# A change to a kernel

A Trainium2 kernel in Tile for eight cores. Each change is traced through the code before it is run; then its result is given, and at the end why.

## The inputs

From the reference program:

~~~python
kernel_name = 'mk_seq_postln_d1_jaxref_r8_d86d16'
_drawn_inputs = setup_float32
def setup_float32(seed: int=0):
    np.random.seed(seed)
    _w = jnp.asarray
    def _L0_attn_setup():
        import jax, jax.numpy as jnp
        import numpy as np
        B, S, D_IN, D_H = (8, 512, 128, 128)
        def _uniform(k, shape, bound):
            return jax.random.uniform(k, shape, jnp.float32, -bound, bound)
        def log_g(v):
            return jnp.where(v >= 0, jnp.log(jnp.where(v >= 0, v + 0.5, 1.0)), -jax.nn.softplus(-v))
        key = jax.random.key(0)
        ks = jax.random.split(key, 5)
        stdv = 1.0 / np.sqrt(D_IN)
        x = jax.random.normal(ks[0], (B, S, D_IN), jnp.float32)
        Wz = _uniform(ks[1], (D_H, D_IN), stdv)
        bz = _uniform(ks[2], (D_H,), stdv)
        Wh = _uniform(ks[3], (D_H, D_IN), stdv)
        bh = _uniform(ks[4], (D_H,), stdv)
        return {'x': x, 'Wz': Wz, 'bz': bz, 'Wh': Wh, 'bh': bh}
    _L0_attn_in = _L0_attn_setup()
    def _L0_ffn_setup():
        import jax, jax.numpy as jnp
        import numpy as np
        B, T, E, C, H, G = (2, 256, 8, 128, 256, 16)
        key = jax.random.key(0)
        ks = jax.random.split(key, 7)
        return {'hidden_states': jax.random.normal(ks[0], (B, T, C), jnp.float32), 'w_red': jax.random.normal(ks[1], (C, G), jnp.float32) * 0.02, 'wg': jax.random.normal(ks[2], (E, G), jnp.float32), 'W1': jax.random.normal(ks[3], (E, C, H), jnp.float32) * 0.02, 'b1': jax.random.normal(ks[4], (E, H), jnp.float32) * 0.02, 'W2': jax.random.normal(ks[5], (E, H, C), jnp.float32) * 0.02, 'b2': jax.random.normal(ks[6], (E, C), jnp.float32) * 0.02}
    _L0_ffn_in = _L0_ffn_setup()
    _d = {'L0_attn_x': _L0_attn_in['x'], 'L0_attn_Wz': _L0_attn_in['Wz'], 'L0_attn_bz': _L0_attn_in['bz'], 'L0_attn_Wh': _L0_attn_in['Wh'], 'L0_attn_bh': _L0_attn_in['bh'], 'L0_ffn_w_red': _L0_ffn_in['w_red'], 'L0_ffn_wg': _L0_ffn_in['wg'], 'L0_ffn_W1': _L0_ffn_in['W1'], 'L0_ffn_b1': _L0_ffn_in['b1'], 'L0_ffn_W2': _L0_ffn_in['W2'], 'L0_ffn_b2': _L0_ffn_in['b2']}
    _x0 = _d['L0_attn_x']
    _d['L0_attn_x'] = jax.random.normal(jax.random.fold_in(jax.random.key(0), 1), (8, 512, 128), dtype=_x0.dtype)
    del _x0
    return _d
def setup_float32(seed=0):
    import zlib
    import numpy as np
    out = dict(_drawn_inputs(seed))
    spreads = {}
    factors = {'L0_attn_bz': 8.0,
     'L0_ffn_w_red': 8.0,
     'L0_ffn_wg': 8.0,
     'L0_ffn_W1': 8.0,
     'L0_ffn_b1': 8.0,
     'L0_ffn_W2': 8.0,
     'L0_ffn_b2': 8.0}
    for name, (base, spread) in spreads.items():
        noise = np.random.default_rng([zlib.crc32(name.encode()), seed]).standard_normal(out[name].shape)
        drawn = base * np.exp(spread * noise) if base else spread * noise
        out[name] = jnp.asarray(drawn.astype(out[name].dtype))
    for name, factor in factors.items():
        out[name] = (out[name] * factor).astype(out[name].dtype)
    return out
def setup_inputs():
    return {k: jnp.asarray(v).astype(jnp.bfloat16) for k, v in setup_float32(0).items()}
~~~

## The kernel

This version passes the check below.

~~~python
from concourse import mybir
F32 = mybir.dt.float32
BF16 = mybir.dt.bfloat16
U32 = mybir.dt.uint32
ALU = mybir.AluOpType
ACTF = mybir.ActivationFunctionType
AX = mybir.AxisListType
EPS = 1e-5
BIG = 1e30
def input_shard_spec():
    return {"L0_attn_x": (("core_a", "core_b", "hbm"), None, None)}
def kernel(tc, ins, outs):
    nc = tc.nc
    x = ins["L0_attn_x"]
    Wz, bz, Wh, bh = (ins["L0_attn_" + k] for k in ("Wz", "bz", "Wh", "bh"))
    w_red, wg, W1, b1, W2, b2 = (
        ins["L0_ffn_" + k] for k in ("w_red", "wg", "W1", "b1", "W2", "b2")
    )
    out = outs[0]
    with tc.sbuf_pool(name="sb", bufs=1) as sb, tc.psum_pool(name="ps", bufs=1) as ps:
        xin = sb.tile([128, 2, 2, 128], BF16, name="xin")
        xr = x[0, :, :].rearrange("(h p j) c -> h p j c", h=2, j=2)
        wzh = sb.tile([128, 2, 128], BF16, name="wzh")
        bias = sb.tile([128, 2], BF16, name="bias")
        wred = sb.tile([128, 16], BF16, name="wred")
        wgs = sb.tile([8, 16], BF16, name="wgs")
        w1 = sb.tile([128, 8, 128, 2], BF16, name="w1")
        w2 = sb.tile([128, 8, 2, 128], BF16, name="w2")
        b1s = sb.tile([8, 256], BF16, name="b1s")
        b2s = sb.tile([8, 128], BF16, name="b2s")
        nc.sync.dma_start(out=xin[:, 0], in_=xr[0])
        nc.scalar.dma_start(out=wzh[:, 0], in_=Wz[:, :])
        nc.scalar.dma_start(out=wzh[:, 1], in_=Wh[:, :])
        nc.sync.dma_start(out=xin[:, 1], in_=xr[1])
        nc.gpsimd.dma_start(out=bias[:, 0:1], in_=bz[:].rearrange("(p o) -> p o", o=1))
        nc.gpsimd.dma_start(out=bias[:, 1:2], in_=bh[:].rearrange("(p o) -> p o", o=1))
        nc.sync.dma_start(out=wgs[:], in_=wg[:, :])
        nc.sync.dma_start(out=wred[:], in_=w_red[:, :])
        nc.sync.dma_start(
            out=w1[:].rearrange("c e q k -> c e (q k)"), in_=W1[:, :, :].rearrange("e c h -> c e h")
        )
        nc.sync.dma_start(
            out=w2[:].rearrange("q e k c -> q e (k c)"),
            in_=W2[:, :, :].rearrange("e (q k) c -> q e (k c)", k=2),
        )
        nc.gpsimd.dma_start(out=b1s[:], in_=b1[:, :])
        nc.gpsimd.dma_start(out=b2s[:], in_=b2[:, :])
        ident = sb.tile([128, 128], BF16, name="ident")
        nc.vector.memset(ident[:], 1.0)
        nc.gpsimd.affine_select(
            out=ident[:], in_=ident[:], compare_op=ALU.is_equal, fill=0.0, base=0,
            pattern=[[-1, 128]], channel_multiplier=1,
        )
        identf = sb.tile([8, 8], F32, name="identf")
        nc.vector.tensor_copy(identf[:], ident[0:8, 0:8])
        iota8 = sb.tile([128, 8], F32, name="iota8")
        nc.gpsimd.iota(iota8[:], pattern=[[1, 8]], base=0, channel_multiplier=0,
                       allow_small_or_imprecise_dtypes=True)
        cb = sb.tile([128, 152], BF16, name="cb")
        nc.vector.tensor_scalar(cb[:, 0:128], ident[:], -1.0 / 128, None, ALU.add)
        cf = sb.tile([128, 136], F32, name="cf")
        nc.vector.tensor_scalar(cf[:, 0:128], cb[:, 0:128], 0.25, None, ALU.mult)
        mhalf = sb.tile([128, 2], F32, name="mhalf")
        nc.vector.memset(mhalf[:], -0.5)
        onehot = sb.tile([128, 4, 128], BF16, name="onehot")
        nc.gpsimd.memset(onehot[:], 0.0)
        b1a = sb.tile([128, 4, 128, 2], BF16, name="b1a")
        nc.gpsimd.memset(b1a[:], 0.0)
        b2a = sb.tile([128, 2, 128], BF16, name="b2a")
        nc.gpsimd.memset(b2a[:], 0.0)
        bsc = sb.tile([128, 3], F32, name="bsc")
        nc.vector.tensor_scalar(bsc[:, 0:2], bias[:], 0.5, None, ALU.mult)
        nc.vector.tensor_scalar(bsc[:, 2:3], bias[:, 1:2], 2.0, None, ALU.mult)
        pw = ps.tile([128, 2, 128], BF16, name="pw", tag="m", bufs=2)
        nc.tensor.transpose(pw[:, 0], wzh[:, 0], ident[:])
        nc.tensor.transpose(pw[:, 1], wzh[:, 1], ident[:])
        wT = sb.tile([128, 2, 128], BF16, name="wT")
        nc.vector.tensor_copy(wT[:, 0], pw[:, 0])
        nc.vector.tensor_scalar(wT[:, 1], pw[:, 1], 2.0, None, ALU.mult)
        xT = sb.tile([128, 2, 128, 2], BF16, name="xT")
        H = sb.tile([128, 2, 128, 2], F32, name="H")
        def front(h):
            px = ps.tile([128, 2, 128], BF16, name=f"px{h}", tag="m", bufs=2)
            for j in range(2):
                nc.tensor.transpose(px[:, j], xin[:, h, j], ident[:])
            nc.vector.tensor_copy(xT[:, h], px[:].rearrange("d j p -> d p j"))
            kp = ps.tile([128, 2, 256], F32, name=f"kp{h}", tag="m", bufs=2)
            rhs = xT[:, h].rearrange("d p j -> d (p j)")
            nc.tensor.matmul(kp[:, 0], lhsT=wT[:, 0], rhs=rhs, start=True, stop=True)
            nc.tensor.matmul(kp[:, 1], lhsT=wT[:, 1], rhs=rhs, start=True, stop=True)
            t = sb.tile([128, 256], F32, name=f"t{h}")
            t2 = sb.tile([128, 256], F32, name=f"t2{h}")
            u = sb.tile([128, 256], F32, name=f"u{h}")
            a = sb.tile([128, 256], F32, name=f"a{h}")
            tp = sb.tile([128, 256], F32, name=f"tp{h}")
            b = sb.tile([128, 256], F32, name=f"b{h}")
            nc.scalar.activation(t2[:], kp[:, 1], ACTF.Tanh, bias=bsc[:, 1:2], scale=0.25)
            nc.scalar.activation(t[:], kp[:, 0], ACTF.Tanh, bias=bsc[:, 0:1], scale=0.5)
            nc.vector.scalar_tensor_tensor(u[:], kp[:, 1], bsc[:, 2:3], t2[:], ALU.add, ALU.max)
            nc.vector.tensor_scalar(a[:], t[:], -0.5, 0.5, ALU.mult, ALU.add)
            nc.vector.tensor_scalar(tp[:], t[:], 1.0, None, ALU.add)
            nc.vector.scalar_tensor_tensor(b[:], u[:], 1.0, tp[:], ALU.add, ALU.mult)
            init = 2.0 if h == 0 else H[:, 0, 127, 1:2]
            nc.vector.tensor_tensor_scan(
                H[:, h].rearrange("d p j -> d (p j)"), a[:], b[:], init, ALU.mult, ALU.add
            )
        def router_weights():
            sq = sb.tile([8, 16], F32, name="wgsq")
            ssq = sb.tile([8, 1], F32, name="wgssq")
            nc.vector.tensor_tensor(sq[:], wgs[:], wgs[:], ALU.mult)
            nc.vector.tensor_reduce(ssq[:], sq[:], AX.X, ALU.add)
            nc.vector.tensor_scalar(ssq[:], ssq[:], 1e-8, None, ALU.max)
            inv = sb.tile([8, 1], F32, name="wginv")
            nc.gpsimd.tensor_tensor(inv[:], ssq[:], mhalf[0:8, 0:1], ALU.pow)
            wgn = sb.tile([8, 16], F32, name="wgn")
            nc.vector.tensor_scalar(wgn[:], wgs[:], inv[:, 0:1], None, ALU.mult)
            pg = ps.tile([16, 8], F32, name="pg", tag="m", bufs=2)
            nc.tensor.transpose(pg[:], wgn[:], identf[:])
            wgT = sb.tile([16, 8], F32, name="wgT")
            nc.vector.tensor_copy(wgT[:], pg[:])
            pr = ps.tile([16, 128], F32, name="pr", tag="m", bufs=2)
            nc.tensor.matmul(pr[:], lhsT=wred[:], rhs=cb[:, 0:128], start=True, stop=True)
            wrT = sb.tile([16, 128], F32, name="wrT")
            nc.vector.tensor_copy(wrT[:], pr[:])
            pwr = ps.tile([128, 8], F32, name="pwr", tag="m", bufs=2)
            nc.tensor.matmul(pwr[:], lhsT=wrT[:], rhs=wgT[:], start=True, stop=True)
            nc.vector.tensor_scalar(cf[:, 128:136], pwr[:], 0.25, None, ALU.mult)
            r1 = sb.tile([128, 8], F32, name="r1")
            r2 = sb.tile([128, 8], F32, name="r2")
            nc.vector.tensor_copy(cb[:, 128:136], pwr[:])
            nc.vector.tensor_tensor(r1[:], pwr[:], cb[:, 128:136], ALU.subtract)
            nc.vector.tensor_copy(cb[:, 136:144], r1[:])
            nc.vector.tensor_tensor(r2[:], r1[:], cb[:, 136:144], ALU.subtract)
            nc.vector.tensor_copy(cb[:, 144:152], r2[:])
        def expert_bias():
            mp = sb.tile([8, 4], F32, name="mp")
            nb = sb.tile([8, 4], F32, name="nb")
            ms = sb.tile([8, 2], F32, name="ms")
            nc.vector.tensor_tensor(mp[:], ident[0:8, 0:4], ident[0:8, 4:8], ALU.add)
            nc.vector.tensor_scalar(nb[:], mp[:], -1.0, BIG, ALU.add, ALU.mult)
            nc.vector.tensor_reduce(ms[:], identf[:].rearrange("e (s p) -> e s p", s=2), AX.X, ALU.add)
            for p in range(4):
                nc.vector.tensor_scalar(
                    b1a[0:8, p].rearrange("e q k -> e (q k)"), b1s[:],
                    mp[:, p : p + 1], nb[:, p : p + 1], ALU.mult, ALU.add,
                )
            for s in range(2):
                nc.vector.tensor_scalar(b2a[0:8, s], b2s[:], ms[:, s : s + 1], None, ALU.mult)
        every = [sb.tile([128, 8, 256], BF16, name=f"every{h}") for h in range(2)]
        ots = []
        def back(h):
            psy = ps.tile([128, 2, 136], F32, name=f"psy{h}", tag="m", bufs=2)
            ssq = sb.tile([128, 2], F32, name=f"ssq{h}")
            junk = sb.tile([128, 2, 128], F32, name=f"junk{h}")
            rstd = sb.tile([128, 2], F32, name=f"rstd{h}")
            mx = sb.tile([128, 2, 8], F32, name=f"mx{h}")
            ix = sb.tile([128, 2, 8], U32, name=f"ix{h}")
            m = sb.tile([128, 2, 2], F32, name=f"msk{h}")
            D = sb.tile([128, 2, 2, 128], BF16, name=f"D{h}")
            x1 = sb.tile([128, 2, 128], BF16, name=f"x1{h}")
            for j in range(2):
                y = psy[:, j]
                nc.tensor.matmul(y, lhsT=H[:, h, :, j], rhs=cf[:], start=True, stop=False)
                xl = xT[:, h, :, j]
                nc.tensor.matmul(y, lhsT=xl, rhs=cb[:, 0:136], start=False, stop=False)
                nc.tensor.matmul(psy[:, j, 128:136], lhsT=xl, rhs=cb[:, 136:144], start=False, stop=False)
                nc.tensor.matmul(psy[:, j, 128:136], lhsT=xl, rhs=cb[:, 144:152], start=False, stop=True)
            for j in range(2):
                nc.scalar.activation(
                    junk[:, j], psy[:, j, 0:128], ACTF.Square, scale=128.0 ** -0.5,
                    accum_out=ssq[:, j : j + 1],
                )
            nc.vector.tensor_scalar(rstd[:], ssq[:], EPS, None, ALU.add)
            nc.gpsimd.tensor_tensor(rstd[:], rstd[:], mhalf[:], ALU.pow)
            for j in range(2):
                lg = psy[:, j, 128:136]
                nc.vector.max(mx[:, j], lg)
                nc.vector.max_index(ix[:, j], mx[:, j], lg)
                nc.vector.tensor_scalar(m[:, j, 0:1], ix[:, j, 0:1], 4.0, None, ALU.is_lt)
                nc.vector.tensor_scalar(m[:, j, 1:2], ix[:, j, 0:1], 4.0, None, ALU.is_ge)
                nc.vector.tensor_scalar(onehot[:, 2 * h + j, 0:8], iota8[:], ix[:, j, 0:1], None, ALU.is_equal)
                for s in range(2):
                    nc.vector.tensor_scalar(D[:, j, s], ident[:], m[:, j, s : s + 1], None, ALU.mult)
            for j in range(2):
                nc.vector.tensor_scalar(x1[:, j], psy[:, j, 0:128], rstd[:, j : j + 1], None, ALU.mult)
            nh = sb.tile([128, 2], F32, name=f"nh{h}")
            bi = sb.tile([128, 2], F32, name=f"bi{h}")
            th = sb.tile([128, 2, 8], F32, name=f"th{h}")
            sr = sb.tile([128, 2], F32, name=f"sr{h}")
            w = sb.tile([128, 2, 2], F32, name=f"w{h}")
            nc.vector.tensor_scalar(nh[:], rstd[:], -0.5, None, ALU.mult)
            nc.vector.scalar_tensor_tensor(bi[:], mx[:, :, 0], -1.0, nh[:], ALU.mult, ALU.mult)
            for j in range(2):
                nc.scalar.activation(th[:, j], psy[:, j, 128:136], ACTF.Tanh,
                                     bias=bi[:, j : j + 1], scale=nh[:, j : j + 1])
            nc.vector.tensor_scalar(th[:], th[:], 1.0, None, ALU.add)
            nc.vector.reciprocal(th[:], th[:])
            nc.vector.tensor_reduce(sr[:], th[:], AX.X, ALU.add)
            nc.vector.tensor_scalar(sr[:], sr[:], 2.0, -8.0, ALU.mult, ALU.add)
            nc.vector.reciprocal(sr[:], sr[:])
            for j in range(2):
                nc.vector.tensor_scalar(w[:, j], m[:, j], sr[:, j : j + 1], None, ALU.mult)
            psx = ps.tile([128, 2, 2, 128], F32, name=f"psx{h}", tag="m", bufs=2)
            pso = ps.tile([128, 2, 128], F32, name=f"pso{h}", tag="m", bufs=2)
            xm = sb.tile([128, 2, 256], BF16, name=f"xm{h}")
            oh = sb.tile([128, 256], BF16, name=f"oh{h}")
            for j in range(2):
                nc.tensor.matmul(pso[:, j], lhsT=onehot[:, 2 * h + j], rhs=ident[:], start=True, stop=True)
            nc.scalar.copy(oh[:], pso[:].rearrange("e j t -> e (j t)"))
            for j in range(2):
                nc.tensor.matmul(psx[:, j], lhsT=x1[:, j], rhs=D[:, j].rearrange("t s u -> t (s u)"),
                                 start=True, stop=True)
            nc.vector.tensor_copy(xm[:, 0].rearrange("c (j t) -> c j t", j=2), psx[:, :, 0])
            nc.scalar.copy(xm[:, 1].rearrange("c (j t) -> c j t", j=2), psx[:, :, 1])
            gh = sb.tile([128, 8, 256], BF16, name=f"gh{h}")
            for q in range(2):
                p1 = ps.tile([128, 4, 256], F32, name=f"p1{h}{q}", tag="p1", bufs=2)
                for i in range(4):
                    p, k = 2 * q + i // 2, i % 2
                    nc.tensor.matmul(p1[:, i], lhsT=b1a[:, p, :, k], rhs=oh[:], start=True, stop=False)
                    nc.tensor.matmul(p1[:, i], lhsT=w1[:, p, :, k], rhs=xm[:, 0], start=False, stop=False)
                    nc.tensor.matmul(p1[:, i], lhsT=w1[:, 4 + p, :, k], rhs=xm[:, 1], start=False, stop=True)
                nc.scalar.activation(
                    gh[:, 4 * q : 4 * q + 4].rearrange("a i t -> a (i t)"),
                    p1[:].rearrange("a i t -> a (i t)"), ACTF.Gelu,
                )
            z = sb.tile([128, 2, 128], F32, name=f"z{h}")
            mv = sb.tile([128, 2, 2], F32, name=f"mv{h}")
            st = sb.tile([128, 2, 6], F32, name=f"st{h}")
            r2 = sb.tile([128, 2], F32, name=f"rs2{h}")
            ot = sb.tile([128, 256], BF16, name=f"ot{h}")
            for j in range(2):
                p2 = ps.tile([128, 2, 128], F32, name=f"p2{h}{j}", tag="p2", bufs=2)
                js = slice(j * 128, (j + 1) * 128)
                nc.tensor.matmul(p2[:], lhsT=oh[:, js], rhs=b2a[:], start=True, stop=False)
                for i in range(8):
                    p, k = i // 2, i % 2
                    nc.tensor.matmul(p2[:], lhsT=gh[:, i, js], rhs=w2[:, p::4, k, :],
                                     start=False, stop=(i == 7))
                nc.vector.scalar_tensor_tensor(z[:, j], p2[:, 0], w[:, j, 0:1], x1[:, j], ALU.mult, ALU.add)
                nc.vector.scalar_tensor_tensor(z[:, j], p2[:, 1], w[:, j, 1:2], z[:, j], ALU.mult, ALU.add)
                nc.vector.bn_stats(st[:, j], z[:, j])
                nc.vector.bn_aggr(mv[:, j], st[:, j])
            nc.vector.tensor_scalar(r2[:], mv[:, :, 1], EPS, None, ALU.add)
            nc.gpsimd.tensor_tensor(r2[:], r2[:], mhalf[:], ALU.pow)
            for j in range(2):
                nc.vector.tensor_scalar(ot[:, j * 128 : (j + 1) * 128], z[:, j], mv[:, j, 0:1],
                                        r2[:, j : j + 1], ALU.subtract, ALU.mult)
            ots.append(ot)
        front(0)
        router_weights()
        front(1)
        expert_bias()
        outr = out[:, :, :].rearrange("r (h p j) c -> h p r (j c)", h=2, j=2)
        with tc.collective(
            replica_groups=[list(range(8))], shared_outs=[every[0][:], every[1][:]], sems=2
        ) as cc:
            for h in range(2):
                back(h)
                cc.remote_dma_broadcast_einops(
                    every[h][:], ots[h][:], remote_sem=cc.sems[h], repeat="R p f -> S p R f"
                )
                cc.wait_inc(cc.sems[h], 16, acquire=[every[h][:]])
                nc.sync.dma_start(out=outr[h], in_=every[h][:])
~~~

## The check

Each version is built for the chip and then run in the instruction-level simulator with its race detector on. The run must end, and the outputs must be finite and agree with the reference within bounds. A version can fail by a data race, a semaphore race, a deadlock, NaN or inf, wrong values, a read of memory that it has not written, or a refusal by the build. The simulator fills memory that was never written with NaN and refuses most reads of bytes that still belong to an earlier tile. Tile gives a tile its slot at its first write; tiles of one tag take their slots in the order in which the code first writes them, while other ready work may be reordered; a deadlock over slots is found when the kernel is built.

## Change 1, to the kernel above

~~~diff
--- before.py
+++ after.py
@@ -11,13 +11,20 @@
     return {"L0_attn_x": (("core_a", "core_b", "hbm"), None, None)}
 def kernel(tc, ins, outs):
     nc = tc.nc
+    V, A, G, P = nc.vector, nc.scalar, nc.gpsimd, nc.tensor
     x = ins["L0_attn_x"]
     Wz, bz, Wh, bh = (ins["L0_attn_" + k] for k in ("Wz", "bz", "Wh", "bh"))
     w_red, wg, W1, b1, W2, b2 = (
         ins["L0_ffn_" + k] for k in ("w_red", "wg", "W1", "b1", "W2", "b2")
     )
     out = outs[0]
-    with tc.sbuf_pool(name="sb", bufs=1) as sb, tc.psum_pool(name="ps", bufs=1) as ps:
+    with (
+        tc.sbuf_pool(name="sb", bufs=1) as sb,
+        tc.psum_pool(name="ps", bufs=1) as ps,
+        tc.manual_schedule(),
+    ):
+        def bank(tag, shape, dt, name):
+            return ps.tile(shape, dt, name=name, tag=tag, bufs=1)
         xin = sb.tile([128, 2, 2, 128], BF16, name="xin")
         xr = x[0, :, :].rearrange("(h p j) c -> h p j c", h=2, j=2)
         wzh = sb.tile([128, 2, 128], BF16, name="wzh")
@@ -29,236 +36,290 @@
         b1s = sb.tile([8, 256], BF16, name="b1s")
         b2s = sb.tile([8, 128], BF16, name="b2s")
         nc.sync.dma_start(out=xin[:, 0], in_=xr[0])
-        nc.scalar.dma_start(out=wzh[:, 0], in_=Wz[:, :])
-        nc.scalar.dma_start(out=wzh[:, 1], in_=Wh[:, :])
+        A.dma_start(out=bias[:, 0:1], in_=bz[:].rearrange("(p o) -> p o", o=1))
+        nc.sync.dma_start(out=wzh[:, 1], in_=Wh[:, :])
+        nc.sync.dma_start(out=wzh[:, 0], in_=Wz[:, :])
+        A.dma_start(out=bias[:, 1:2], in_=bh[:].rearrange("(p o) -> p o", o=1))
         nc.sync.dma_start(out=xin[:, 1], in_=xr[1])
-        nc.gpsimd.dma_start(out=bias[:, 0:1], in_=bz[:].rearrange("(p o) -> p o", o=1))
-        nc.gpsimd.dma_start(out=bias[:, 1:2], in_=bh[:].rearrange("(p o) -> p o", o=1))
         nc.sync.dma_start(out=wgs[:], in_=wg[:, :])
         nc.sync.dma_start(out=wred[:], in_=w_red[:, :])
+        nc.sync.dma_start(out=b1s[:], in_=b1[:, :])
         nc.sync.dma_start(
             out=w1[:].rearrange("c e q k -> c e (q k)"), in_=W1[:, :, :].rearrange("e c h -> c e h")
         )
+        nc.sync.dma_start(out=b2s[:], in_=b2[:, :])
         nc.sync.dma_start(
             out=w2[:].rearrange("q e k c -> q e (k c)"),
             in_=W2[:, :, :].rearrange("e (q k) c -> q e (k c)", k=2),
         )
-        nc.gpsimd.dma_start(out=b1s[:], in_=b1[:, :])
-        nc.gpsimd.dma_start(out=b2s[:], in_=b2[:, :])
         ident = sb.tile([128, 128], BF16, name="ident")
-        nc.vector.memset(ident[:], 1.0)
-        nc.gpsimd.affine_select(
+        G.memset(ident[:], 1.0)
+        G.affine_select(
             out=ident[:], in_=ident[:], compare_op=ALU.is_equal, fill=0.0, base=0,
             pattern=[[-1, 128]], channel_multiplier=1,
         )
+        iota8 = sb.tile([128, 8], F32, name="iota8")
+        G.iota(iota8[:], pattern=[[1, 8]], base=0, channel_multiplier=0,
+               allow_small_or_imprecise_dtypes=True)
         identf = sb.tile([8, 8], F32, name="identf")
-        nc.vector.tensor_copy(identf[:], ident[0:8, 0:8])
-        iota8 = sb.tile([128, 8], F32, name="iota8")
-        nc.gpsimd.iota(iota8[:], pattern=[[1, 8]], base=0, channel_multiplier=0,
-                       allow_small_or_imprecise_dtypes=True)
+        G.tensor_copy(identf[:], ident[0:8, 0:8])
+        b1a = sb.tile([128, 4, 128, 2], BF16, name="b1a")
+        b2a = sb.tile([128, 2, 128], BF16, name="b2a")
+        onehot = sb.tile([128, 4, 128], BF16, name="onehot")
+        mhalf = sb.tile([128, 2], F32, name="mhalf")
+        G.memset(mhalf[:], -0.5)
+        warm = sb.tile([128, 1], F32, name="warm")
+        V.memset(warm[:], 0.0)
+        A.activation(warm[:], warm[:], ACTF.Sigmoid)
+        V.memset(onehot[:], 0.0)
+        V.memset(b1a[:], 0.0)
+        V.memset(b2a[:], 0.0)
         cb = sb.tile([128, 152], BF16, name="cb")
-        nc.vector.tensor_scalar(cb[:, 0:128], ident[:], -1.0 / 128, None, ALU.add)
+        V.tensor_scalar(cb[:, 0:128], ident[:], -1.0 / 128, None, ALU.add)
         cf = sb.tile([128, 136], F32, name="cf")
-        nc.vector.tensor_scalar(cf[:, 0:128], cb[:, 0:128], 0.25, None, ALU.mult)
-        mhalf = sb.tile([128, 2], F32, name="mhalf")
-        nc.vector.memset(mhalf[:], -0.5)
-        onehot = sb.tile([128, 4, 128], BF16, name="onehot")
-        nc.gpsimd.memset(onehot[:], 0.0)
-        b1a = sb.tile([128, 4, 128, 2], BF16, name="b1a")
-        nc.gpsimd.memset(b1a[:], 0.0)
-        b2a = sb.tile([128, 2, 128], BF16, name="b2a")
-        nc.gpsimd.memset(b2a[:], 0.0)
-        bsc = sb.tile([128, 3], F32, name="bsc")
-        nc.vector.tensor_scalar(bsc[:, 0:2], bias[:], 0.5, None, ALU.mult)
-        nc.vector.tensor_scalar(bsc[:, 2:3], bias[:, 1:2], 2.0, None, ALU.mult)
-        pw = ps.tile([128, 2, 128], BF16, name="pw", tag="m", bufs=2)
-        nc.tensor.transpose(pw[:, 0], wzh[:, 0], ident[:])
-        nc.tensor.transpose(pw[:, 1], wzh[:, 1], ident[:])
-        wT = sb.tile([128, 2, 128], BF16, name="wT")
-        nc.vector.tensor_copy(wT[:, 0], pw[:, 0])
-        nc.vector.tensor_scalar(wT[:, 1], pw[:, 1], 2.0, None, ALU.mult)
+        V.tensor_copy(cf[:, 0:128], cb[:, 0:128])
         xT = sb.tile([128, 2, 128, 2], BF16, name="xT")
         H = sb.tile([128, 2, 128, 2], F32, name="H")
-        def front(h):
-            px = ps.tile([128, 2, 128], BF16, name=f"px{h}", tag="m", bufs=2)
-            for j in range(2):
-                nc.tensor.transpose(px[:, j], xin[:, h, j], ident[:])
-            nc.vector.tensor_copy(xT[:, h], px[:].rearrange("d j p -> d p j"))
-            kp = ps.tile([128, 2, 256], F32, name=f"kp{h}", tag="m", bufs=2)
+        bsc = sb.tile([128, 4], F32, name="bsc")
+        wT = sb.tile([128, 2, 128], BF16, name="wT")
+        kps = [None, None]
+        def xpose(h):
+            px = bank(f"b{h}", [128, 2, 128], BF16, f"px{h}")
+            for j in range(2):
+                P.transpose(px[:, j], xin[:, h, j], ident[:])
+            V.tensor_copy(xT[:, h], px[:].rearrange("d j p -> d p j"))
+        def proj(h):
+            kp = bank(f"p1{h}", [128, 4, 256], F32, f"kp{h}")
+            kps[h] = kp
             rhs = xT[:, h].rearrange("d p j -> d (p j)")
-            nc.tensor.matmul(kp[:, 0], lhsT=wT[:, 0], rhs=rhs, start=True, stop=True)
-            nc.tensor.matmul(kp[:, 1], lhsT=wT[:, 1], rhs=rhs, start=True, stop=True)
-            t = sb.tile([128, 256], F32, name=f"t{h}")
-            t2 = sb.tile([128, 256], F32, name=f"t2{h}")
-            u = sb.tile([128, 256], F32, name=f"u{h}")
-            a = sb.tile([128, 256], F32, name=f"a{h}")
-            tp = sb.tile([128, 256], F32, name=f"tp{h}")
-            b = sb.tile([128, 256], F32, name=f"b{h}")
-            nc.scalar.activation(t2[:], kp[:, 1], ACTF.Tanh, bias=bsc[:, 1:2], scale=0.25)
-            nc.scalar.activation(t[:], kp[:, 0], ACTF.Tanh, bias=bsc[:, 0:1], scale=0.5)
-            nc.vector.scalar_tensor_tensor(u[:], kp[:, 1], bsc[:, 2:3], t2[:], ALU.add, ALU.max)
-            nc.vector.tensor_scalar(a[:], t[:], -0.5, 0.5, ALU.mult, ALU.add)
-            nc.vector.tensor_scalar(tp[:], t[:], 1.0, None, ALU.add)
-            nc.vector.scalar_tensor_tensor(b[:], u[:], 1.0, tp[:], ALU.add, ALU.mult)
-            init = 2.0 if h == 0 else H[:, 0, 127, 1:2]
-            nc.vector.tensor_tensor_scan(
+            P.matmul(kp[:, 2], lhsT=wT[:, 1], rhs=rhs, start=True, stop=True)
+            P.matmul(kp[:, 0], lhsT=wT[:, 0], rhs=rhs, start=True, stop=True)
+        gate = {}
+        def gates(h):
+            kp = kps[h]
+            sg = sb.tile([128, 256], F32, name=f"sg{h}")
+            z = sb.tile([128, 256], F32, name=f"zz{h}")
+            a = sb.tile([128, 256], F32, name=f"aa{h}")
+            g = sb.tile([128, 256], F32, name=f"gg{h}")
+            b = sb.tile([128, 256], F32, name=f"bb{h}")
+            A.activation(sg[:], kp[:, 2], ACTF.Sigmoid, bias=bsc[:, 1:2])
+            A.activation(z[:], kp[:, 0], ACTF.Sigmoid, bias=bsc[:, 0:1])
+            A.activation(a[:], kp[:, 0], ACTF.Sigmoid, bias=bsc[:, 2:3], scale=-1.0)
+            V.scalar_tensor_tensor(g[:], kp[:, 2], bsc[:, 3:4], sg[:], ALU.add, ALU.max)
+            V.tensor_tensor(b[:], g[:], z[:], ALU.mult)
+            gate[h] = (a, b)
+        def scan(h):
+            a, b = gate[h]
+            init = 0.5 if h == 0 else H[:, 0, 127, 1:2]
+            V.tensor_tensor_scan(
                 H[:, h].rearrange("d p j -> d (p j)"), a[:], b[:], init, ALU.mult, ALU.add
             )
-        def router_weights():
+        wgT = sb.tile([16, 8], F32, name="wgT")
+        wrT = sb.tile([16, 128], F32, name="wrT")
+        pr_ = {}
+        def router_weights_a():
             sq = sb.tile([8, 16], F32, name="wgsq")
             ssq = sb.tile([8, 1], F32, name="wgssq")
-            nc.vector.tensor_tensor(sq[:], wgs[:], wgs[:], ALU.mult)
-            nc.vector.tensor_reduce(ssq[:], sq[:], AX.X, ALU.add)
-            nc.vector.tensor_scalar(ssq[:], ssq[:], 1e-8, None, ALU.max)
-            inv = sb.tile([8, 1], F32, name="wginv")
-            nc.gpsimd.tensor_tensor(inv[:], ssq[:], mhalf[0:8, 0:1], ALU.pow)
             wgn = sb.tile([8, 16], F32, name="wgn")
-            nc.vector.tensor_scalar(wgn[:], wgs[:], inv[:, 0:1], None, ALU.mult)
-            pg = ps.tile([16, 8], F32, name="pg", tag="m", bufs=2)
-            nc.tensor.transpose(pg[:], wgn[:], identf[:])
-            wgT = sb.tile([16, 8], F32, name="wgT")
-            nc.vector.tensor_copy(wgT[:], pg[:])
-            pr = ps.tile([16, 128], F32, name="pr", tag="m", bufs=2)
-            nc.tensor.matmul(pr[:], lhsT=wred[:], rhs=cb[:, 0:128], start=True, stop=True)
-            wrT = sb.tile([16, 128], F32, name="wrT")
-            nc.vector.tensor_copy(wrT[:], pr[:])
-            pwr = ps.tile([128, 8], F32, name="pwr", tag="m", bufs=2)
-            nc.tensor.matmul(pwr[:], lhsT=wrT[:], rhs=wgT[:], start=True, stop=True)
-            nc.vector.tensor_scalar(cf[:, 128:136], pwr[:], 0.25, None, ALU.mult)
+            G.tensor_tensor(sq[:], wgs[:], wgs[:], ALU.mult)
+            V.tensor_reduce(ssq[:], sq[:], AX.X, ALU.add)
+            G.scalar_tensor_tensor(ssq[:], ssq[:], 1e-8, mhalf[0:8, 0:1], ALU.max, ALU.pow)
+            G.tensor_scalar(wgn[:], wgs[:], ssq[:, 0:1], None, ALU.mult)
+            pg = bank("b3", [16, 8], F32, "pg")
+            P.transpose(pg[:], wgn[:], identf[:])
+            V.tensor_copy(wgT[:], pg[:])
+            pr = bank("b2", [16, 128], F32, "pr")
+            P.matmul(pr[:], lhsT=wred[:], rhs=cb[:, 0:128], start=True, stop=True)
+            V.tensor_copy(wrT[:], pr[:])
+        def router_weights_b():
+            pwr = bank("b3", [128, 8], F32, "pwr")
+            P.matmul(pwr[:], lhsT=wrT[:], rhs=wgT[:], start=True, stop=True)
+            w = cf[:, 128:136]
+            V.tensor_copy(w, pwr[:])
             r1 = sb.tile([128, 8], F32, name="r1")
             r2 = sb.tile([128, 8], F32, name="r2")
-            nc.vector.tensor_copy(cb[:, 128:136], pwr[:])
-            nc.vector.tensor_tensor(r1[:], pwr[:], cb[:, 128:136], ALU.subtract)
-            nc.vector.tensor_copy(cb[:, 136:144], r1[:])
-            nc.vector.tensor_tensor(r2[:], r1[:], cb[:, 136:144], ALU.subtract)
-            nc.vector.tensor_copy(cb[:, 144:152], r2[:])
+            V.tensor_copy(cb[:, 128:136], w)
+            V.tensor_tensor(r1[:], w, cb[:, 128:136], ALU.subtract)
+            V.tensor_copy(cb[:, 136:144], r1[:])
+            V.tensor_tensor(r2[:], r1[:], cb[:, 136:144], ALU.subtract)
+            V.tensor_copy(cb[:, 144:152], r2[:])
         def expert_bias():
             mp = sb.tile([8, 4], F32, name="mp")
             nb = sb.tile([8, 4], F32, name="nb")
             ms = sb.tile([8, 2], F32, name="ms")
-            nc.vector.tensor_tensor(mp[:], ident[0:8, 0:4], ident[0:8, 4:8], ALU.add)
-            nc.vector.tensor_scalar(nb[:], mp[:], -1.0, BIG, ALU.add, ALU.mult)
-            nc.vector.tensor_reduce(ms[:], identf[:].rearrange("e (s p) -> e s p", s=2), AX.X, ALU.add)
+            G.tensor_tensor(mp[:], identf[:, 0:4], identf[:, 4:8], ALU.add)
+            G.tensor_scalar(nb[:], mp[:], -1.0, BIG, ALU.add, ALU.mult)
+            V.tensor_reduce(ms[:], identf[:].rearrange("e (s p) -> e s p", s=2), AX.X, ALU.add)
             for p in range(4):
-                nc.vector.tensor_scalar(
+                G.tensor_scalar(
                     b1a[0:8, p].rearrange("e q k -> e (q k)"), b1s[:],
                     mp[:, p : p + 1], nb[:, p : p + 1], ALU.mult, ALU.add,
                 )
             for s in range(2):
-                nc.vector.tensor_scalar(b2a[0:8, s], b2s[:], ms[:, s : s + 1], None, ALU.mult)
+                G.tensor_scalar(b2a[0:8, s], b2s[:], ms[:, s : s + 1], None, ALU.mult)
         every = [sb.tile([128, 8, 256], BF16, name=f"every{h}") for h in range(2)]
-        ots = []
-        def back(h):
-            psy = ps.tile([128, 2, 136], F32, name=f"psy{h}", tag="m", bufs=2)
-            ssq = sb.tile([128, 2], F32, name=f"ssq{h}")
-            junk = sb.tile([128, 2, 128], F32, name=f"junk{h}")
-            rstd = sb.tile([128, 2], F32, name=f"rstd{h}")
-            mx = sb.tile([128, 2, 8], F32, name=f"mx{h}")
-            ix = sb.tile([128, 2, 8], U32, name=f"ix{h}")
-            m = sb.tile([128, 2, 2], F32, name=f"msk{h}")
-            D = sb.tile([128, 2, 2, 128], BF16, name=f"D{h}")
-            x1 = sb.tile([128, 2, 128], BF16, name=f"x1{h}")
-            for j in range(2):
-                y = psy[:, j]
-                nc.tensor.matmul(y, lhsT=H[:, h, :, j], rhs=cf[:], start=True, stop=False)
+        ots = [sb.tile([128, 256], BF16, name=f"ot{h}") for h in range(2)]
+        S = [{}, {}]
+        def T(h, name, shape, dt=F32):
+            t = sb.tile(shape, dt, name=f"{name}_{h}")
+            S[h][name] = t
+            return t
+        def ymm(h):
+            psy = bank(f"b{h}", [128, 2, 136], F32, f"psy{h}")
+            S[h]["psy"] = psy
+            for j in range(2):
                 xl = xT[:, h, :, j]
-                nc.tensor.matmul(y, lhsT=xl, rhs=cb[:, 0:136], start=False, stop=False)
-                nc.tensor.matmul(psy[:, j, 128:136], lhsT=xl, rhs=cb[:, 136:144], start=False, stop=False)
-                nc.tensor.matmul(psy[:, j, 128:136], lhsT=xl, rhs=cb[:, 144:152], start=False, stop=True)
-            for j in range(2):
-                nc.scalar.activation(
-                    junk[:, j], psy[:, j, 0:128], ACTF.Square, scale=128.0 ** -0.5,
-                    accum_out=ssq[:, j : j + 1],
-                )
-            nc.vector.tensor_scalar(rstd[:], ssq[:], EPS, None, ALU.add)
-            nc.gpsimd.tensor_tensor(rstd[:], rstd[:], mhalf[:], ALU.pow)
+                P.matmul(psy[:, j], lhsT=xl, rhs=cb[:, 0:136], start=True, stop=False)
+                P.matmul(psy[:, j, 128:136], lhsT=xl, rhs=cb[:, 136:144], start=False, stop=False)
+                P.matmul(psy[:, j, 128:136], lhsT=xl, rhs=cb[:, 144:152], start=False, stop=False)
+                P.matmul(psy[:, j], lhsT=H[:, h, :, j], rhs=cf[:], start=False, stop=True)
+        def squares(h):
+            psy = S[h]["psy"]
+            ssq = T(h, "ssq", [128, 2])
+            junk = T(h, "junk", [128, 2, 128])
+            rstd = T(h, "rstd", [128, 2])
+            for j in range(2):
+                A.activation(junk[:, j], psy[:, j, 0:128], ACTF.Square, scale=128.0 ** -0.5,
+                             accum_out=ssq[:, j : j + 1])
+            G.scalar_tensor_tensor(rstd[:], ssq[:], EPS, mhalf[:], ALU.add, ALU.pow)
+        def argmax(h):
+            psy = S[h]["psy"]
+            mx = T(h, "mx", [128, 2, 8])
+            ix = T(h, "ix", [128, 2, 8], U32)
+            m = T(h, "m", [128, 2, 2], BF16)
+            D = T(h, "D", [128, 2, 2, 128], BF16)
             for j in range(2):
                 lg = psy[:, j, 128:136]
-                nc.vector.max(mx[:, j], lg)
-                nc.vector.max_index(ix[:, j], mx[:, j], lg)
-                nc.vector.tensor_scalar(m[:, j, 0:1], ix[:, j, 0:1], 4.0, None, ALU.is_lt)
-                nc.vector.tensor_scalar(m[:, j, 1:2], ix[:, j, 0:1], 4.0, None, ALU.is_ge)
-                nc.vector.tensor_scalar(onehot[:, 2 * h + j, 0:8], iota8[:], ix[:, j, 0:1], None, ALU.is_equal)
-                for s in range(2):
-                    nc.vector.tensor_scalar(D[:, j, s], ident[:], m[:, j, s : s + 1], None, ALU.mult)
-            for j in range(2):
-                nc.vector.tensor_scalar(x1[:, j], psy[:, j, 0:128], rstd[:, j : j + 1], None, ALU.mult)
-            nh = sb.tile([128, 2], F32, name=f"nh{h}")
-            bi = sb.tile([128, 2], F32, name=f"bi{h}")
-            th = sb.tile([128, 2, 8], F32, name=f"th{h}")
-            sr = sb.tile([128, 2], F32, name=f"sr{h}")
-            w = sb.tile([128, 2, 2], F32, name=f"w{h}")
-            nc.vector.tensor_scalar(nh[:], rstd[:], -0.5, None, ALU.mult)
-            nc.vector.scalar_tensor_tensor(bi[:], mx[:, :, 0], -1.0, nh[:], ALU.mult, ALU.mult)
-            for j in range(2):
-                nc.scalar.activation(th[:, j], psy[:, j, 128:136], ACTF.Tanh,
-                                     bias=bi[:, j : j + 1], scale=nh[:, j : j + 1])
-            nc.vector.tensor_scalar(th[:], th[:], 1.0, None, ALU.add)
-            nc.vector.reciprocal(th[:], th[:])
-            nc.vector.tensor_reduce(sr[:], th[:], AX.X, ALU.add)
-            nc.vector.tensor_scalar(sr[:], sr[:], 2.0, -8.0, ALU.mult, ALU.add)
-            nc.vector.reciprocal(sr[:], sr[:])
-            for j in range(2):
-                nc.vector.tensor_scalar(w[:, j], m[:, j], sr[:, j : j + 1], None, ALU.mult)
-            psx = ps.tile([128, 2, 2, 128], F32, name=f"psx{h}", tag="m", bufs=2)
-            pso = ps.tile([128, 2, 128], F32, name=f"pso{h}", tag="m", bufs=2)
-            xm = sb.tile([128, 2, 256], BF16, name=f"xm{h}")
-            oh = sb.tile([128, 256], BF16, name=f"oh{h}")
-            for j in range(2):
-                nc.tensor.matmul(pso[:, j], lhsT=onehot[:, 2 * h + j], rhs=ident[:], start=True, stop=True)
-            nc.scalar.copy(oh[:], pso[:].rearrange("e j t -> e (j t)"))
-            for j in range(2):
-                nc.tensor.matmul(psx[:, j], lhsT=x1[:, j], rhs=D[:, j].rearrange("t s u -> t (s u)"),
-                                 start=True, stop=True)
-            nc.vector.tensor_copy(xm[:, 0].rearrange("c (j t) -> c j t", j=2), psx[:, :, 0])
-            nc.scalar.copy(xm[:, 1].rearrange("c (j t) -> c j t", j=2), psx[:, :, 1])
-            gh = sb.tile([128, 8, 256], BF16, name=f"gh{h}")
-            for q in range(2):
-                p1 = ps.tile([128, 4, 256], F32, name=f"p1{h}{q}", tag="p1", bufs=2)
-                for i in range(4):
-                    p, k = 2 * q + i // 2, i % 2
-                    nc.tensor.matmul(p1[:, i], lhsT=b1a[:, p, :, k], rhs=oh[:], start=True, stop=False)
-                    nc.tensor.matmul(p1[:, i], lhsT=w1[:, p, :, k], rhs=xm[:, 0], start=False, stop=False)
-                    nc.tensor.matmul(p1[:, i], lhsT=w1[:, 4 + p, :, k], rhs=xm[:, 1], start=False, stop=True)
-                nc.scalar.activation(
-                    gh[:, 4 * q : 4 * q + 4].rearrange("a i t -> a (i t)"),
-                    p1[:].rearrange("a i t -> a (i t)"), ACTF.Gelu,
-                )
-            z = sb.tile([128, 2, 128], F32, name=f"z{h}")
-            mv = sb.tile([128, 2, 2], F32, name=f"mv{h}")
-            st = sb.tile([128, 2, 6], F32, name=f"st{h}")
-            r2 = sb.tile([128, 2], F32, name=f"rs2{h}")
-            ot = sb.tile([128, 256], BF16, name=f"ot{h}")
-            for j in range(2):
-                p2 = ps.tile([128, 2, 128], F32, name=f"p2{h}{j}", tag="p2", bufs=2)
-                js = slice(j * 128, (j + 1) * 128)
-                nc.tensor.matmul(p2[:], lhsT=oh[:, js], rhs=b2a[:], start=True, stop=False)
-                for i in range(8):
-                    p, k = i // 2, i % 2
-                    nc.tensor.matmul(p2[:], lhsT=gh[:, i, js], rhs=w2[:, p::4, k, :],
-                                     start=False, stop=(i == 7))
-                nc.vector.scalar_tensor_tensor(z[:, j], p2[:, 0], w[:, j, 0:1], x1[:, j], ALU.mult, ALU.add)
-                nc.vector.scalar_tensor_tensor(z[:, j], p2[:, 1], w[:, j, 1:2], z[:, j], ALU.mult, ALU.add)
-                nc.vector.bn_stats(st[:, j], z[:, j])
-                nc.vector.bn_aggr(mv[:, j], st[:, j])
-            nc.vector.tensor_scalar(r2[:], mv[:, :, 1], EPS, None, ALU.add)
-            nc.gpsimd.tensor_tensor(r2[:], r2[:], mhalf[:], ALU.pow)
-            for j in range(2):
-                nc.vector.tensor_scalar(ot[:, j * 128 : (j + 1) * 128], z[:, j], mv[:, j, 0:1],
-                                        r2[:, j : j + 1], ALU.subtract, ALU.mult)
-            ots.append(ot)
-        front(0)
-        router_weights()
-        front(1)
+                V.max(mx[:, j], lg)
+                V.max_index(ix[:, j], mx[:, j], lg)
+            V.tensor_scalar(m[:, :, 0], ix[:, :, 0], 4.0, None, ALU.is_lt)
+            V.tensor_scalar(m[:, :, 1], ix[:, :, 0], 4.0, None, ALU.is_ge)
+            V.tensor_tensor(
+                D[:], ident[:, None, None, :].to_broadcast([128, 2, 2, 128]),
+                m[:, :, :, None].to_broadcast([128, 2, 2, 128]), ALU.mult)
+            for j in range(2):
+                V.tensor_scalar(onehot[:, 2 * h + j, 0:8], iota8[:], ix[:, j, 0:1], None, ALU.is_equal)
+        def ohT(h):
+            pso = bank(f"b{2+h}", [128, 2, 128], F32, f"pso{h}")
+            oh = T(h, "oh", [128, 256], BF16)
+            for j in range(2):
+                P.matmul(pso[:, j], lhsT=onehot[:, 2 * h + j], rhs=ident[:], start=True, stop=True)
+            A.copy(oh[:], pso[:].rearrange("e j t -> e (j t)"))
+        def x1xm(h):
+            psy, rstd, D = S[h]["psy"], S[h]["rstd"], S[h]["D"]
+            x1 = T(h, "x1", [128, 2, 128], BF16)
+            V.tensor_scalar(x1[:, 0], psy[:, 0, 0:128], rstd[:, 0:1], None, ALU.mult)
+            V.tensor_scalar(x1[:, 1], psy[:, 1, 0:128], rstd[:, 1:2], None, ALU.mult)
+            psx = bank(f"b{2+h}", [128, 2, 2, 128], F32, f"psx{h}")
+            xm = T(h, "xm", [128, 2, 256], BF16)
+            for j in range(2):
+                P.matmul(psx[:, j], lhsT=x1[:, j], rhs=D[:, j].rearrange("t s u -> t (s u)"),
+                         start=True, stop=True)
+            V.tensor_copy(xm[:, 0].rearrange("c (j t) -> c j t", j=2), psx[:, :, 0])
+            A.copy(xm[:, 1].rearrange("c (j t) -> c j t", j=2), psx[:, :, 1])
+        def score(h):
+            psy, rstd, mx, m = (S[h][k] for k in ("psy", "rstd", "mx", "m"))
+            nh = T(h, "nh", [128, 2])
+            bi = T(h, "bi", [128, 2])
+            th = T(h, "th", [128, 2, 8])
+            sr = T(h, "sr", [128, 2])
+            w = T(h, "w", [128, 2, 2])
+            V.tensor_scalar(nh[:], rstd[:], -0.5, None, ALU.mult)
+            V.scalar_tensor_tensor(bi[:], mx[:, :, 0], -1.0, nh[:], ALU.mult, ALU.mult)
+            for j in range(2):
+                A.activation(th[:, j], psy[:, j, 128:136], ACTF.Tanh,
+                             bias=bi[:, j : j + 1], scale=nh[:, j : j + 1])
+            V.tensor_scalar(th[:], th[:], 1.0, None, ALU.add)
+            V.reciprocal(th[:], th[:])
+            V.tensor_reduce(sr[:], th[:], AX.X, ALU.add)
+            V.tensor_scalar(sr[:], sr[:], 2.0, -8.0, ALU.mult, ALU.add)
+            V.reciprocal(sr[:], sr[:])
+            for j in range(2):
+                V.tensor_scalar(w[:, j], m[:, j], sr[:, j : j + 1], None, ALU.mult)
+        def l1(h, q):
+            oh, xm = S[h]["oh"], S[h]["xm"]
+            gh = S[h].get("gh") or T(h, "gh", [128, 8, 256], BF16)
+            p1 = bank(f"p1{q}", [128, 4, 256], F32, f"p1_{h}{q}")
+            for i in range(4):
+                p, k = 2 * q + i // 2, i % 2
+                P.matmul(p1[:, i], lhsT=b1a[:, p, :, k], rhs=oh[:], start=True, stop=False)
+                P.matmul(p1[:, i], lhsT=w1[:, p, :, k], rhs=xm[:, 0], start=False, stop=False)
+                P.matmul(p1[:, i], lhsT=w1[:, 4 + p, :, k], rhs=xm[:, 1], start=False, stop=True)
+            A.activation(
+                gh[:, 4 * q : 4 * q + 4].rearrange("a i t -> a (i t)"),
+                p1[:].rearrange("a i t -> a (i t)"), ACTF.Gelu,
+            )
+        def l2(h, j):
+            oh, gh, w, x1 = (S[h][k] for k in ("oh", "gh", "w", "x1"))
+            if j == 0:
+                T(h, "z", [128, 2, 128])
+                T(h, "mv", [128, 2, 2])
+                T(h, "st", [128, 2, 6])
+                T(h, "r2", [128, 2])
+            z, mv, st, r2 = (S[h][k] for k in ("z", "mv", "st", "r2"))
+            p2 = bank(f"b{h + 2 * j}", [128, 2, 128], F32, f"p2_{h}{j}")
+            js = slice(j * 128, (j + 1) * 128)
+            P.matmul(p2[:], lhsT=oh[:, js], rhs=b2a[:], start=True, stop=False)
+            for i in range(8):
+                p, k = i // 2, i % 2
+                P.matmul(p2[:], lhsT=gh[:, i, js], rhs=w2[:, p::4, k, :], start=False, stop=(i == 7))
+            V.scalar_tensor_tensor(z[:, j], p2[:, 0], w[:, j, 0:1], x1[:, j], ALU.mult, ALU.add)
+            V.scalar_tensor_tensor(z[:, j], p2[:, 1], w[:, j, 1:2], z[:, j], ALU.mult, ALU.add)
+            V.bn_stats(st[:, j], z[:, j])
+            V.bn_aggr(mv[:, j], st[:, j])
+            G.scalar_tensor_tensor(r2[:, j : j + 1], mv[:, j, 1:2], EPS, mhalf[:, 0:1], ALU.add, ALU.pow)
+            V.tensor_scalar(ots[h][:, js], z[:, j], mv[:, j, 0:1], r2[:, j : j + 1],
+                            ALU.subtract, ALU.mult)
+        xpose(0)
+        pw = bank("b2", [128, 128], BF16, "pw0")
+        P.transpose(pw[:], wzh[:, 1], ident[:])
+        V.tensor_copy(wT[:, 1], pw[:])
+        pw = bank("b3", [128, 128], BF16, "pw1")
+        P.transpose(pw[:], wzh[:, 0], ident[:])
+        A.copy(wT[:, 0], pw[:])
+        V.tensor_copy(bsc[:, 0:2], bias[:])
+        proj(0)
+        V.tensor_scalar(bsc[:, 2:3], bias[:, 0:1], -1.0, None, ALU.mult)
+        V.tensor_scalar(bsc[:, 3:4], bias[:, 1:2], 0.5, None, ALU.add)
+        xpose(1)
+        proj(1)
+        gates(0)
+        router_weights_a()
+        scan(0)
+        router_weights_b()
+        gates(1)
+        ymm(0)
+        squares(0)
         expert_bias()
+        argmax(0)
+        ohT(0)
+        scan(1)
+        x1xm(0)
+        ymm(1)
         outr = out[:, :, :].rearrange("r (h p j) c -> h p r (j c)", h=2, j=2)
         with tc.collective(
             replica_groups=[list(range(8))], shared_outs=[every[0][:], every[1][:]], sems=2
         ) as cc:
-            for h in range(2):
-                back(h)
+            def send(h):
                 cc.remote_dma_broadcast_einops(
                     every[h][:], ots[h][:], remote_sem=cc.sems[h], repeat="R p f -> S p R f"
                 )
                 cc.wait_inc(cc.sems[h], 16, acquire=[every[h][:]])
-                nc.sync.dma_start(out=outr[h], in_=every[h][:])
+            squares(1)
+            l1(0, 0)
+            l1(0, 1)
+            argmax(1)
+            ohT(1)
+            x1xm(1)
+            score(0)
+            l2(0, 0)
+            l2(0, 1)
+            score(1)
+            send(0)
+            l1(1, 0)
+            l1(1, 1)
+            nc.sync.dma_start(out=outr[0], in_=every[0][:])
+            l2(1, 0)
+            l2(1, 1)
+            send(1)
+            nc.sync.dma_start(out=outr[1], in_=every[1][:])
~~~

### Trace

1. Hunks in order.
 - `V, A, G, P` alias the engines; `tc.manual_schedule()` is added; `bank()` makes PSUM tiles with `bufs=1`.
 - Loads: the `bias` halves move to the scalar queue; `wzh`, `b1s` and `b2s` move to the sync queue.
 - Constants: `ident`, `identf` and `mhalf` are built on `G`; `onehot`, `b1a` and `b2a` are cleared on `V`; `warm` is new; `cf` loses its 0.25; `bsc` grows to 4 columns.
 - `front` splits into `xpose`, `proj`, `gates`, `scan`, using tags `b0`, `b1`, `p10`, `p11`.
 - The router splits into a and b on tags `b2`, `b3`, with parts moved to `G`.
 - `back` splits into `ymm`, `squares`, `argmax`, `ohT`, `x1xm`, `score`, `l1`, `l2`.
 - The tail interleaves both halves; `send(h)` holds the broadcast and the wait; the output DMAs are moved.

2. PSUM space. Tags `b0` to `b3` hold at most `psx` [128,2,2,128] F32, which is 2048 bytes, one bank each. `p10` and `p11` hold [128,4,256] F32, which is 4096 bytes, two banks each. The total is 4 + 4 = 8 banks, exactly the eight that exist.

3. Do the one-slot tags form a cycle when each engine runs in written order?
 - `b0`: `px0`, `psy0`, `p2_00`. The last `psy0` readers are the Tanh calls in `score(0)`, written before `l2(0, 0)`.
 - `b1`: `px1`, `psy1`, `p2_10`. `score(1)` precedes `l2(1, 0)`.
 - `b2`: `pw0`, `pr`, `pso0`, `psx0`, `p2_01`. Each is copied out before the next: `V.tensor_copy(wT[:, 1], pw[:])`, then `wrT`, `oh`, `xm`.
 - `b3`: `pw1`, `pg`, `pwr`, `pso1`, `psx1`, `p2_11`. `router_weights_b` finishes before `ohT(1)`.
 - `p10`: `kp0`, `p1_00`, `p1_10`; `p11`: `kp1`, `p1_01`, `p1_11`. `gates(0)` and `gates(1)` both precede `l1(0, 0)`, and each Gelu precedes the next tile of its tag.
 Every release is written earlier than the claim that needs it, so the written order satisfies all the waits at once.

4. Does every read follow a write? `proj(0)` reads `wT[:, 1]` (V copy), `wT[:, 0]` (A copy) and `xT[:, 0]`. `gates(0)` reads `bsc` columns 0 to 3, all written before it. `ymm(0)` reads `cb[:, 0:152]` and `cf[:, 0:136]`; columns 128 onward come from `router_weights_b`, written earlier. `l1(0, 0)` reads all of `b1a`: `V.memset(b1a[:], 0.0)` fills 128 partitions, then `expert_bias` writes rows 0 to 7. `onehot` is cleared whole, and `argmax(h)` fills columns 0:8 of slots 2h and 2h+1. The `kp` tile has slices 1 and 3 unwritten, and only 0 and 2 are read.

5. Do the gates keep their algebra? Earlier, `u+1` equals twice g and `tp` equals twice z, so H was four times the state, undone by 0.25 and started at 2.0. Now `wT[:, 1]` is unscaled, g = max(k + bh + 0.5, sigmoid(k + bh)), and b = g·z. `bsc[:, 3:4]` is bh + 0.5 and `bsc[:, 2:3]` is −bz. With `scale=-1.0`, a = sigmoid(−k − bz) = 1 − z. The start is 0.5, and `cf` is unscaled in both parts. For v ≥ 0, v + 0.5 is at least sigmoid(v), and below zero the order reverses, matching the previous max. The factors agree: 2.0/4 = 0.5.

6. Accumulation in `ymm`. For j=0 the start matmul covers columns 0:136, two more add on 128:136, and the H matmul adds to 0:136. j=1 then starts in the same bank and clears its bits. The Trainium skill's PSUM page says `first_mm` clears bits over the bank and not data; the j=0 group is already complete, so its sum survives. `l1` has two [256] groups per bank, one finished before the next begins, so the same argument holds.

7. Bank conflicts. `kp[:, 2]` lies in the second bank of its tile and `kp[:, 0]` in the first. `V` reads `kp[:, 2]` only after `sg`, produced by the `A` read of that bank. `psx` is copied by `V` and `A` from one bank, and `psy` is read by both. These go through tiles whose same-bank accesses by two engines are serialized; manual ordering changes order, and no line opens a critical section.

8. Operands on `G`. The skill bars GpSimd from PSUM, so operands are checked: `wgs`, `sq`, `ssq`, `mhalf`, `identf`, `mp`, `nb`, `b1s`, `b2s`, `ms`, `mv`, `r2` are all SBUF tiles. The logits and `p2` are read by `V` and `A` only. `G.scalar_tensor_tensor(ssq[:], ssq[:], 1e-8, mhalf[0:8, 0:1], ALU.max, ALU.pow)` gives max(ssq, 1e-8)^−0.5; operand order is right, shapes [8,1]. The older code used pow on this engine through `tensor_tensor`; whether the fused form is accepted there, the Trainium skill does not say. This remains the main open build risk.

9. `D` in `argmax`. `ident[:, None, None, :]` and `m[:, :, :, None]` both broadcast to [128,2,2,128]. Element (j,s,u) is ident[t,u]·m[t,j,s], as the removed loop gave. `m` in BF16 holds only 0 and 1, exact. In `score`, `w` multiplies BF16 `m` by the F32 scalar `sr`, and the output is F32.

10. Names. `S[h].get("gh") or T(...)` makes the tile at q=0 and finds it at q=1, provided a tile is truthy. `T` assigns every tile to variable `t` but passes a distinct `name`; could they share one slot? `every` is built in a comprehension with distinct names and both stay live for `shared_outs`, which suggests the name sets the tag. The names `r2` and `r2_0` differ.

11. The `warm` activation reads after `V.memset(warm[:], 0.0)`. The `bias` DMAs write disjoint columns, and `V.tensor_copy(bsc[:, 0:2], bias[:])` reads both.

12. Collective. `send(0)` follows both `l2(0, ·)`, so all 256 columns of `ots[0]` are written. `wait_inc(cc.sems[0], 16, acquire=[every[0][:]])` precedes the DMA from `every[0]`. Half 1 uses `sems[1]` and `every[1]`, so no increment serves two waits. Each core issues its send before its own wait; a wait that blocks later work therefore depends only on peers' sends, which precede their waits. No ring arises.

13. Numerics. The H matmul now comes last and the logits sum in another order, all in fp32; only a near tie could change an expert. The `EPS` and pow forms equal the earlier pairs.

14. Weighing. No certain fault was found. The riskiest new accesses are the single-slot PSUM reuses; that of `psy0` by `p2_00` and of `psy1` by `p2_10` is closed by `score(h)` standing before `l2(h, 0)`. The residual doubt is builder acceptance of the fused `G` operation with pow. The forecast is a pass.

Verdict before the run: it passes the check (chance of passing: 77 in 100).

### Result

The version was refused by the build.

~~~text
ValueError: I-193: Engine Pool is invalid for TensorScalarPtr instruction. Must be DVE. A scalar_tensor_tensor runs only on the Vector engine (DVE), and the compiler refuses the program. Use nc.vector.scalar_tensor_tensor
~~~

## Trying a fix

Step 8's open question is this fault: I-193's TensorScalarPtr on Pool is the fused `G.scalar_tensor_tensor`. The same form stands in `router_weights_a`, `squares` and `l2`. All three need splitting into a Vector floor or add, then the Pool `tensor_tensor` pow that the passing kernel used.

~~~diff
--- before.py
+++ after.py
@@ -124,5 +124,6 @@
             G.tensor_tensor(sq[:], wgs[:], wgs[:], ALU.mult)
             V.tensor_reduce(ssq[:], sq[:], AX.X, ALU.add)
-            G.scalar_tensor_tensor(ssq[:], ssq[:], 1e-8, mhalf[0:8, 0:1], ALU.max, ALU.pow)
+            V.tensor_scalar(ssq[:], ssq[:], 1e-8, None, ALU.max)
+            G.tensor_tensor(ssq[:], ssq[:], mhalf[0:8, 0:1], ALU.pow)
             G.tensor_scalar(wgn[:], wgs[:], ssq[:, 0:1], None, ALU.mult)
             pg = bank("b3", [16, 8], F32, "pg")
@@ -182,5 +183,6 @@
                 A.activation(junk[:, j], psy[:, j, 0:128], ACTF.Square, scale=128.0 ** -0.5,
                              accum_out=ssq[:, j : j + 1])
-            G.scalar_tensor_tensor(rstd[:], ssq[:], EPS, mhalf[:], ALU.add, ALU.pow)
+            V.tensor_scalar(rstd[:], ssq[:], EPS, None, ALU.add)
+            G.tensor_tensor(rstd[:], rstd[:], mhalf[:], ALU.pow)
         def argmax(h):
             psy = S[h]["psy"]
@@ -268,5 +270,6 @@
             V.bn_stats(st[:, j], z[:, j])
             V.bn_aggr(mv[:, j], st[:, j])
-            G.scalar_tensor_tensor(r2[:, j : j + 1], mv[:, j, 1:2], EPS, mhalf[:, 0:1], ALU.add, ALU.pow)
+            V.tensor_scalar(r2[:, j : j + 1], mv[:, j, 1:2], EPS, None, ALU.add)
+            G.tensor_tensor(r2[:, j : j + 1], r2[:, j : j + 1], mhalf[:, 0:1], ALU.pow)
             V.tensor_scalar(ots[h][:, js], z[:, j], mv[:, j, 0:1], r2[:, j : j + 1],
                             ALU.subtract, ALU.mult)
~~~

No `scalar_tensor_tensor` remains on Pool, and each replacement pair repeats forms that the passing kernel used. Values, tiles and PSUM space are unchanged, and each new Vector line stands after its producer and before its consumer, so the written order still resolves. The refusal may have hidden another one: `G.tensor_scalar` with pointer scalars in `wgn` and `expert_bias`, or a slot or race fault under manual ordering. These lower the chance moderately. Chance of passing: 77 in 100.

The patched version passed the check.

The run confirms that the message is gone and that the whole patched version passes the check; it was not run on a chip, and none of the three hunks was tested alone. The patch cures the fault for the check. It gives up having the floor and both adds on GpSimd. "All three need splitting into a Vector floor or add" is too strong: `G.tensor_scalar(nb[:], mp[:], -1.0, BIG, ALU.add, ALU.mult)` was accepted with immediates.

## Why change 1 failed

The deciding rule comes from the message: a scalar_tensor_tensor runs only on the Vector engine. Operands, memory and dtype play no part. Before the change every such call was `nc.vector.scalar_tensor_tensor`, and each power on GpSimd was a plain `nc.gpsimd.tensor_tensor` after a separate Vector `tensor_scalar`; that split protected these lines.

On a chip. The build refuses this version, so no program exists and nothing reaches a chip.

The trace in hindsight. Step 8 reached the right construct and failed to decide. It checked that GpSimd operands lie in SBUF, and the shapes and operand order of the router call, then left engine legality as "the main open build risk" while step 14 still forecast a pass. The printed code gave warning: these three calls, like the `G.tensor_scalar` and `G.tensor_copy` calls, had a pairing of engine and instruction with no precedent in the passing kernel. That is a warning, not proof; the rule itself is in the message. Step 8 quoted one of the three sites, and its operand list omits `rstd`.

Step 12 speaks of a wait "that blocks later work"; `cc.wait_inc` here executes nothing and holds no engine, and only this core's later accesses to the acquired `every[h]`, and the end of the kernel, wait for the count. Its conclusion of no ring stands. Step 4 says that `l1(0, 0)` reads all of `b1a`, but with `p, k = 2 * q + i // 2, i % 2` and q=0 it reads only p = 0 and 1; `l1(0, 1)` reads the other half. Its conclusion holds, since the memset and `expert_bias` are written before both.

To carry over. When a change moves or fuses elementwise work onto GpSimd, check each instruction kind against that engine separately from its operands' memory: scalar_tensor_tensor is accepted only on the Vector engine, even where every operand is in SBUF.
